# A change to a kernel

A Trainium2 kernel in raw Bass. Each change is traced through the code before it is run; then its result is given, and at the end why.

## The inputs

From the reference program:

~~~python
kernel_name = 'mk_seq_postln_d1_jaxref_r8_6379e1'
_drawn_inputs = setup_inputs
def setup_inputs(seed: int=0):
    np.random.seed(seed)
    _w = jnp.asarray
    def _L0_attn_setup():
        import jax, jax.numpy as jnp
        import numpy as np
        B, S, D_MODEL = (4, 256, 128)
        NUM_HEADS, HEAD_DIM = (16, 64)
        EPS = 1e-06
        key = jax.random.key(seed)
        ks = jax.random.split(key, 6)
        hd = NUM_HEADS * HEAD_DIM
        scale_in = 1.0 / np.sqrt(D_MODEL)
        scale_hd = 1.0 / np.sqrt(hd)
        return {'x': jax.random.normal(ks[0], (B, S, D_MODEL), dtype=jnp.float32), 'w_q': jax.random.normal(ks[1], (D_MODEL, hd), dtype=jnp.float32) * scale_in, 'w_k': jax.random.normal(ks[2], (D_MODEL, hd), dtype=jnp.float32) * scale_in, 'w_v': jax.random.normal(ks[3], (D_MODEL, hd), dtype=jnp.float32) * scale_in, 'w_proj': jax.random.normal(ks[4], (hd, D_MODEL), dtype=jnp.float32) * scale_hd, 'b_proj': jax.random.normal(ks[5], (D_MODEL,), dtype=jnp.float32) * 0.01, 'ln_gamma': jnp.ones((D_MODEL,), dtype=jnp.float32), 'ln_beta': jnp.zeros((D_MODEL,), dtype=jnp.float32)}
    _L0_attn_in = _L0_attn_setup()
    def _L0_ffn_setup():
        import jax, jax.numpy as jnp
        import numpy as np
        DIM = 128
        HIDDEN = 384
        SCALE = 1.0 / 127.0
        def _dequant(w_int, dtype):
            return w_int.astype(dtype) * jnp.asarray(SCALE, dtype)
        key = jax.random.key(seed)
        k_x, k_g, k_u, k_d = jax.random.split(key, 4)
        x = jax.random.normal(k_x, (4, 256, DIM), dtype=jnp.float32)
        w_gate = jax.random.randint(k_g, (HIDDEN, DIM), -127, 128, dtype=jnp.int32)
        w_up = jax.random.randint(k_u, (HIDDEN, DIM), -127, 128, dtype=jnp.int32)
        w_down = jax.random.randint(k_d, (DIM, HIDDEN), -127, 128, dtype=jnp.int32)
        return {'x': x, 'w_gate': w_gate, 'w_up': w_up, 'w_down': w_down}
    _L0_ffn_in = _L0_ffn_setup()
    _d = {'L0_attn_x': _L0_attn_in['x'], 'L0_attn_w_q': _L0_attn_in['w_q'], 'L0_attn_w_k': _L0_attn_in['w_k'], 'L0_attn_w_v': _L0_attn_in['w_v'], 'L0_attn_w_proj': _L0_attn_in['w_proj'], 'L0_attn_b_proj': _L0_attn_in['b_proj'], 'L0_attn_ln_gamma': _L0_attn_in['ln_gamma'], 'L0_attn_ln_beta': _L0_attn_in['ln_beta'], 'L0_ffn_w_gate': _L0_ffn_in['w_gate'], 'L0_ffn_w_up': _L0_ffn_in['w_up'], 'L0_ffn_w_down': _L0_ffn_in['w_down']}
    _x0 = _d['L0_attn_x']
    _d['L0_attn_x'] = jax.random.normal(jax.random.fold_in(jax.random.key(seed), 1), (4, 1024, 128), dtype=_x0.dtype)
    del _x0
    return _d
def setup_inputs(seed=0):
    import zlib
    import numpy as np
    out = dict(_drawn_inputs(seed))
    spreads = {'L0_attn_ln_gamma': (1.0, 0.2), 'L0_attn_ln_beta': (0.0, 0.1)}
    factors = {'L0_attn_b_proj': 6.191}
    for name, (base, spread) in spreads.items():
        noise = np.random.default_rng([zlib.crc32(name.encode()), seed]).standard_normal(out[name].shape)
        drawn = base * np.exp(spread * noise) if base else spread * noise
        out[name] = jnp.asarray(drawn.astype(out[name].dtype))
    for name, factor in factors.items():
        out[name] = (out[name] * factor).astype(out[name].dtype)
    return out
~~~

## The kernel

This version passes the check below. Parts that the changes do not touch are left out, as marked.

~~~python
from contextlib import ExitStack
import concourse.bass as bass
from concourse import mybir
F32 = mybir.dt.float32
F16 = mybir.dt.float16
I32 = mybir.dt.int32
ALU = mybir.AluOpType
ACT = mybir.ActivationFunctionType
AX_X = mybir.AxisListType.X
ROWS = (slice(0, 64), slice(64, 128))
def attention_ffn_program(nc, x, w_q, w_k, w_v, w_proj, b_proj, ln_gamma, ln_beta, w_gate, w_up, w_down, out):
    B, S, D = x.shape
    HD = w_q.shape[1]
    HIDDEN = w_gate.shape[0]
    DH = 64
    T = B * S
    TILES = T // 128
    KT = S // 128
    PB = HD // 128
    PAIRS = B * PB
    HB = HIDDEN // 128
    GROUP = 512
    GT = GROUP // 128
    GROUPS = T // GROUP
    RING = 4
    W_SCALE = 64.0
    Q_SCALE = DH ** -0.5 / W_SCALE
    MAXJ = 2 * KT * 2
    assert D == 128 and S == 1024 and DH * 2 == 128 and PB == 8
    with ExitStack() as ctx:
        def sb(name, shape, dt):
            return ctx.enter_context(nc.sbuf_tensor(name, shape, dt))
        def sem(name):
            return ctx.enter_context(nc.semaphore(name))
# ... lines 35 to 42 left out
        q_hh = [[sb(f"q_hh{s}{h}", [128, S], F16) for h in range(2)] for s in range(2)]
        q_lm = [[sb(f"q_lm{s}{h}", [128, S], F16) for h in range(2)] for s in range(2)]
        k_hl = [[sb(f"k_hl{s}{h}", [128, S], F16) for h in range(2)] for s in range(2)]
        k_h1 = [[sb(f"k_h1{s}{h}", [128, S], F16) for h in range(2)] for s in range(2)]
        v_slot = [sb(f"v_slot{s}", [128, KT, 128], F32) for s in range(2)]
        probs = sb("probs", [128, RING, 2, S], F32)
# ... lines 49 to 53 left out
        tile_max = sb("tile_max", [128, MAXJ // 2, 2], F32)
        max16 = sb("max16", [128, MAXJ // 2], F16)
        max_rows = sb("max_rows", [MAXJ // 2, 128], F16)
        ident = sb("ident", [128, 128], F32)
        neg_ident = sb("neg_ident", [128, 128], F16)
# ... lines 59 to 76 left out
        mean_var = [[sb(f"mean_var{k}{s}", [128, GT, 2], F32) for s in range(2)] for k in range(3)]
        rstd = [[sb(f"rstd{k}{s}", [128, GT], F32) for s in range(2)] for k in range(3)]
        minus_half = sb("minus_half", [128, GT], F32)
        EPS = (1e-6, 1e-5, 1e-5)
        eps_tile = [sb(f"eps_tile{k}", [128, GT], F32) for k in range(3)]
        ps = ctx.enter_context(nc.psum_tensor("ps", [128, 4096], F32))
        score_ps = [ps[:, h * S:(h + 1) * S] for h in range(2)]
        o_ps = ps[:, 2048:3072]
        side = ps[:, 3072:4096]
        side_bank = [ps[:, 3072:3584], ps[:, 3584:4096]]
        gate_ps = ps[:, 0:HB * GROUP]
        up_ps = ps[:, HB * GROUP:2 * HB * GROUP]
        turn_ps, down_ps = side_bank
        x_loaded = [sem(f"x_loaded{b}") for b in range(B)]
        qkv_loaded = sem("qkv_loaded")
        ffn_loaded = sem("ffn_loaded")
        vec_loaded = sem("vec_loaded")
        wp_loaded = sem("wp_loaded")
        made = sem("made")
# ... lines 96 to 114 left out
        k_high = sem("k_high")
        q_low = sem("q_low")
        k_low = sem("k_low")
        q_twin = sem("q_twin")
        k_twin = sem("k_twin")
        v_kept = sem("v_kept")
        max_scores = sem("max_scores")
        row_max = sem("row_max")
        m_joined = sem("m_joined")
        m_turned = sem("m_turned")
        m_rows = sem("m_rows")
        scores = sem("scores")
        exped = sem("exped")
        weighed = sem("weighed")
# ... lines 129 to 131 left out
        sum_kept = sem("sum_kept")
# ... lines 133 to 135 left out
        y_added = sem("y_added")
# ... lines 137 to 150 left out
        downed = sem("downed")
        r2_ready = sem("r2_ready")
        out_ready = sem("out_ready")
        stored = [sem(f"stored{s}") for s in range(2)]
        NSUM = 2 * (KT - 1)
        LAST = PAIRS - 1
        MAX_TILES = {2: (0, 0, 0, 1, 2), 3: (1, 1, 1, 2, 2), 4: (1, 1, 0, 0, 2), 5: (1, 1, 1, 2, 2),
                     6: (1, 1, 1, 2, 2), 7: (1, 1, 1, 1, 0)}
        O_AT = (4, 3)
        O_TILES = 12
        assert sum(map(sum, MAX_TILES.values())) == MAXJ
        block = ctx.enter_context(nc.Block())
        class Pair:
            def __init__(self, eng, i, off):
                self.eng, self.i, self.off, self.kept = eng, i, off, {}
            def times(self, n, more=0):
                if isinstance(self.i, int):
                    return (2 * self.i + self.off) * n + more
                if n not in self.kept:
                    self.kept[n] = self.eng.snap(self.i * (2 * n))
                return self.kept[n] + (self.off * n + more)
            def second(self, n, more=0):
                if isinstance(self.i, int):
                    return (2 * self.i + self.off) // 2 * n + more
                key = ("half", n)
                if key not in self.kept:
                    self.kept[key] = self.eng.snap(self.i * n)
                return self.kept[key] + (self.off // 2 * n + more)
            def batch(self, n, more=0):
                if isinstance(self.i, int):
                    return (2 * self.i + self.off) // PB * n + more
                return self.eng.snap((self.i + self.off // 2) // (PB // 2) * n + more)
            def step(self, by):
                other = Pair(self.eng, self.i, self.off + by)
                other.kept = self.kept
                return other
            def batch_cols(self):
                if isinstance(self.i, int):
                    b = (2 * self.i + self.off) // PB
                    return slice(b * S, (b + 1) * S)
                return bass.ds(self.eng.snap((self.i + self.off // 2) // (PB // 2) * S), S)
            def cols(self):
                if isinstance(self.i, int):
                    g = 2 * self.i + self.off
                    return slice(g * GROUP, (g + 1) * GROUP)
                return bass.ds(self.times(GROUP), GROUP)
            @property
            def early(self):
                return isinstance(self.i, int) and 2 * self.i + self.off < 2
            @property
            def parity(self):
                return self.off % 2
        def over_pairs(eng, pair):
            for k in range(3):
                pair(Pair(eng, k // 2, k % 2), k, False)
            with eng.Fori(1, (PAIRS - 2) // 2) as i:
                kept = {}
                for off in (1, 2):
                    this = Pair(eng, i, off)
                    this.kept = kept
                    pair(this, 2, False)
            pair(Pair(eng, LAST // 2, LAST % 2), 2, True)
        def over_groups(eng, first_norm, second_norm, third_norm):
            def step(i, off, ahead):
                kept = {}
                for work, by in ((first_norm, 2), (second_norm, 1), (third_norm, 0)):
                    if work and by <= ahead:
                        g = Pair(eng, i, off + by)
                        g.kept = kept
                        work(g)
# ... lines 221 to 285 left out
        def _(pool):
# ... lines 287 to 307 left out
            def norm_o(r, first):
                pool.wait_ge(inverted, r.times(KT, KT))
                pool.wait_ge(o_kept, r.times(1, 1))
                if not first:
                    pool.wait_ge(projected, r.times(1))
                pool.tensor_tensor(o_norm[:, :], o_raw[r.parity][:, :], row_inv[:, :], ALU.mult)\
                    .then_inc(o_normed, 1)
            def pair(p, behind, last):
                tot = prob_sum[p.parity]
                for kt in range(1, KT):
                    for h in range(2):
                        pool.wait_ge(exped, p.times(2 * KT, 2 * kt + h + 1))
                        if kt == 1 and behind == 2:
                            pool.wait_ge(sum_spread, p.times(1, -1))
                        if kt == 1:
                            a = probs[:, 0, h, :]
                        else:
                            pool.wait_ge(summed, p.times(NSUM, 2 * (kt - 2) + h + 1))
                            a = tot[:, h, :]
                        pool.tensor_tensor(tot[:, h, :], a, probs[:, kt % RING, h, :], ALU.add).then_inc(summed, 1)
                    if kt == 2 and behind == 2:
                        norm_o(p.step(-2), False)
# ... lines 330 to 333 left out
            def rstd_of(g, k, joined, done):
                s = g.parity
                pool.wait_ge(joined, g.times(1, 1))
                pool.tensor_tensor(rstd[k][s][:, :], mean_var[k][s][:, :, 1], eps_tile[k][:, :], ALU.add)\
                    .then_inc(eps_added[k], 1)
                pool.wait_ge(eps_added[k], g.times(1, 1))
                pool.tensor_tensor(rstd[k][s][:, :], rstd[k][s][:, :], minus_half[:, :], ALU.pow).then_inc(done, 1)
            def first_norm(g):
                rstd_of(g, 0, norm_stats[0], rstd_done[0])
                s = g.parity
                pool.wait_ge(t_ready, g.times(1, 1))
                tiles = t_buf[s].rearrange("p (t d) -> p t d", d=D)
                pool.tensor_tensor(tiles, tiles, gamma_all[:, :].unsqueeze(1).to_broadcast([128, GT, D]), ALU.mult)\
                    .then_inc(gamma_done, 1)
                pool.wait_ge(gamma_done, g.times(1, 1))
                pool.tensor_tensor(r1_buf[s], t_buf[s], x_tok[:, g.cols()], ALU.add).then_inc(r1_ready, 1)
            def second_norm(g):
                rstd_of(g, 1, norm_stats[1], rstd_done[1])
            def third_norm(g):
                rstd_of(g, 2, norm_stats[2], rstd_done[2])
            over_groups(pool, first_norm, second_norm, third_norm)
        @block.scalar
        def _(act):
# ... lines 357 to 367 left out
            for k in range(3):
                act.activation(w_split[:, :, 2 * k, :], w_stage[k].rearrange("p (j n) -> p j n", n=128),
                               ACT.Copy, scale=W_SCALE).then_inc(w_high, 1)
            for b in range(B):
                act.wait_ge(x_turned, b + 1)
                act.activation(x_split[:, b, 0, :], ps[:, b * S:(b + 1) * S], ACT.Copy).then_inc(x_high, 1)
            for k, w_t in enumerate((wg_t, wu_t, wd_t)):
                act.wait_ge(ffn_turned, k + 1)
                act.activation(w_t[:, :, :], ps[:, k * 512:k * 512 + HIDDEN].rearrange("p (j n) -> p j n", n=128),
                               ACT.Copy).then_inc(ffn_kept, 1)
            def keep_q(n):
                act.wait_ge(q_proj, n.times(1, 1))
                for h in range(2):
                    act.activation(q_hh[n.parity][h][ROWS[h], :], side[ROWS[h], :], ACT.Copy, scale=Q_SCALE)\
                       .then_inc(q_high, 1)
            def keep_k(n):
                act.wait_ge(k_proj, n.times(1, 1))
                for h in range(2):
                    act.activation(k_h1[n.parity][h][ROWS[h], :], side[ROWS[h], :], ACT.Copy, scale=1 / W_SCALE)\
                       .then_inc(k_high, 1)
            def keep_v(n):
                act.wait_ge(v_proj, n.times(1, 1))
                act.activation(v_slot[n.parity][:, :, :], side.rearrange("p (t n) -> p t n", n=128), ACT.Copy,
                               scale=1 / W_SCALE).then_inc(v_kept, 1)
            def keep_max_rows(n, first=False):
                act.wait_ge(m_turned, n.times(1, 1))
                if not first:
                    before = n.step(-1)
                    act.wait_ge(m_here[before.parity], before.second(32, 32))
                act.activation(max_rows[:, :], side[0:MAXJ // 2, 0:128], ACT.Copy).then_inc(m_rows, 1)
            def exp(p, kt, h, first):
                j = 2 * kt + h
                act.wait_ge(scores, p.times(2 * KT, j + 1))
                if kt >= RING:
                    act.wait_ge(weighed, p.times(KT, kt - RING + 1))
                    act.wait_ge(summed, p.times(NSUM, 2 * max(kt - RING - 1, 0) + h + 1))
                elif not first:
                    act.wait_ge(weighed, p.times(KT, kt - RING + 1))
                    act.wait_ge(summed, p.times(NSUM, 2 * (kt - RING) + h + 1))
                act.activation(probs[:, kt % RING, h, :], score_ps[h], ACT.Exp).then_inc(exped, 1)
            def keep_o(q, first):
                act.wait_ge(weighed, q.times(KT, KT))
                if not first:
                    act.wait_ge(o_normed, q.times(1, -1))
                act.activation(o_raw[q.parity][:, :], o_ps, ACT.Copy).then_inc(o_kept, 1)
            def keep_sum(q, first):
                act.wait_ge(sum_spread, q.times(1, 1))
                if not first:
                    act.wait_ge(inverted, q.times(KT))
                act.activation(row_sum[:, :], side, ACT.Copy).then_inc(sum_kept, 1)
            start = Pair(act, 0, 0)
            keep_q(start)
            keep_k(start)
            keep_v(start)
            keep_max_rows(start, True)
            def pair(p, behind, last):
                n, q = p.step(1), p.step(-1)
                first = behind == 0
                if not last:
                    keep_q(n)
                if behind:
                    keep_o(q, behind == 1)
                for kt in range(KT):
                    exp(p, kt, 0, first)
                    if kt == 2 and behind:
                        keep_sum(q, behind == 1)
                    exp(p, kt, 1, first)
                    if kt == 0 and not last:
                        keep_k(n)
                    if kt == 1 and not last:
                        keep_v(n)
                if not last:
                    keep_max_rows(n)
            over_pairs(act, pair)
            end = Pair(act, LAST // 2, LAST % 2)
            keep_o(end, False)
            keep_sum(end, False)
            def turn_kept(g):
                act.wait_ge(x1_turned, g.times(1, 1))
                act.activation(x1_t[g.parity], turn_ps, ACT.Copy).then_inc(x1_t_kept, 1)
            def silu(g):
                act.wait_ge(gated, g.times(1, 1))
                act.wait_ge(h_ready, g.times(1))
                act.activation(sil, gate_ps, ACT.Silu).then_inc(silu_done, 1)
            over_groups(act, None, turn_kept, silu)
        @block.tensor
        def _(pe):
            pe.wait_ge(made, 4)
            for b in range(B):
                pe.wait_ge(x_loaded[b], 16)
                for t in range(b * KT, (b + 1) * KT):
                    mm = pe.transpose(ps[:, t * 128:(t + 1) * 128], x_tok[:, t * D:(t + 1) * D], ident[:, :])
                mm.then_inc(x_turned, 1)
            pe.wait_ge(x_high, B)
            pe.wait_ge(x_low, B)
            pe.wait_ge(ffn_cast, 3)
            for k in range(3):
                for j in range(HB):
                    mm = pe.transpose(ps[:, k * 512 + j * 128:k * 512 + (j + 1) * 128],
                                      ffn_f[k][:, j * 128:(j + 1) * 128], ident[:, :])
                mm.then_inc(ffn_turned, 1)
            def project(n, k, done):
                w = w_slot[n.parity]
                for t, (wp, xp) in enumerate(((2 * k, 1), (2 * k + 1, 0), (2 * k, 0))):
                    for c in range(2):
                        mm = pe.matmul(side_bank[c], w[:, wp, :], x_slot[:, xp, c * 512:(c + 1) * 512],
                                       start=t == 0, stop=t == 2)
                mm.then_inc(done, 1)
            def project_q(n, first=False):
                pe.wait_ge(w_here[n.parity], n.second(16, 16))
                pe.wait_ge(x_here, n.batch(16, 16))
                if not first:
                    pe.wait_ge(m_rows, n.times(1))
                project(n, 0, q_proj)
            def project_k(n):
                pe.wait_ge(q_high, n.times(2, 2))
                pe.wait_ge(q_low, n.times(2, 2))
                project(n, 1, k_proj)
            def project_v(n):
                pe.wait_ge(k_high, n.times(2, 2))
                pe.wait_ge(k_low, n.times(2, 2))
                w = w_slot[n.parity]
                for t in range(KT):
                    for i, (wp, xp) in enumerate(((4, 1), (5, 0), (4, 0))):
                        mm = pe.matmul(side[:, t * 128:(t + 1) * 128], x_slot[:, xp, t * 128:(t + 1) * 128],
                                       w[:, wp, :], start=i == 0, stop=i == 2)
                mm.then_inc(v_proj, 1)
            def max_tiles(n, a, b):
                for c in range(a, b):
                    h, qt, half = c // (2 * KT), c // 2 % KT, c % 2
                    if c == 0:
                        pe.wait_ge(q_twin, n.times(2, 2))
                        pe.wait_ge(k_twin, n.times(2, 2))
                    if c >= 2:
                        pe.wait_ge(row_max, n.times(MAXJ, c - 1))
                    pe.matmul(side_bank[c % 2], q_hh[n.parity][h][:, qt * 128:(qt + 1) * 128],
                              k_hl[n.parity][h][:, half * 512:(half + 1) * 512], start=True, stop=True)\
                      .then_inc(max_scores, 1)
            def turn_max(n):
                pe.wait_ge(m_joined, n.times(1, 1))
                pe.matmul(side[0:MAXJ // 2, 0:128], max16[:, :], neg_ident[:, :], start=True, stop=True)\
                  .then_inc(m_turned, 1)
            def score_high(p, kt, h, first):
                j = 2 * kt + h
                if not (first and j < 2):
                    pe.wait_ge(exped, p.times(2 * KT, j - 1))
                s, keys = p.parity, slice(kt * 128, (kt + 1) * 128)
                for c in range(2):
                    pe.matmul(score_ps[h][:, c * 512:(c + 1) * 512], k_hl[s][h][:, keys],
                              q_hh[s][h][:, c * 512:(c + 1) * 512], start=True, stop=False)
            def score_low(p, kt, h):
                s, keys = p.parity, slice(kt * 128, (kt + 1) * 128)
                if kt == 0 and h == 0:
                    pe.wait_ge(m_here[s], p.second(32, 32))
                for c in range(2):
                    mm = pe.matmul(score_ps[h][:, c * 512:(c + 1) * 512], k_h1[s][h][:, keys],
                                   q_lm[s][h][:, c * 512:(c + 1) * 512], start=False, stop=True)
                mm.then_inc(scores, 1)
            def weigh(p, kt, first):
                pe.wait_ge(exped, p.times(2 * KT, 2 * kt + 2))
                if kt == 0:
                    pe.wait_ge(v_kept, p.times(1, 1))
                    if not first:
                        pe.wait_ge(o_kept, p.times(1))
                for c in range(2):
                    for h in range(2):
                        mm = pe.matmul(o_ps[ROWS[h], c * 512:(c + 1) * 512], v_slot[p.parity][:, kt, ROWS[h]],
                                       probs[:, kt % RING, h, c * 512:(c + 1) * 512],
                                       start=kt == 0, stop=kt == KT - 1)
                mm.then_inc(weighed, 1)
            def spread_sum(q):
                pe.wait_ge(summed, q.times(NSUM, NSUM))
                for c in range(2):
                    for h in range(2):
                        mm = pe.matmul(side[ROWS[h], c * 512:(c + 1) * 512], ones64[:, :],
                                       prob_sum[q.parity][:, h, c * 512:(c + 1) * 512], start=True, stop=True)
                mm.then_inc(sum_spread, 1)
            def project_o(q):
                pe.wait_ge(o_normed, q.times(1, 1))
                pe.wait_ge(wp_here[q.parity], q.second(16, 16))
                for t in range(KT):
                    mm = pe.matmul(side[:, t * D:(t + 1) * D], o_norm[:, t * 128:(t + 1) * 128],
                                   wp_slot[q.parity][:, :], start=True, stop=True)
                mm.then_inc(projected, 1)
            start = Pair(pe, 0, 0)
            pe.wait_ge(ffn_kept, 3)
            project_q(start, True)
            project_k(start)
            project_v(start)
            pe.wait_ge(v_kept, 1)
            max_tiles(start, 0, MAXJ)
            turn_max(start)
            pe.wait_ge(padded, 8)
            pe.wait_ge(consts, 1)
            pe.wait_ge(q_low, 2)
            def pair(p, behind, last):
                n, q, r = p.step(1), p.step(-1), p.step(-2)
                first = behind == 0
                c = 0
                for kt in range(KT):
                    score_high(p, kt, 0, first)
                    if kt == 0:
                        score_high(p, kt, 1, first)
                        if not last:
                            project_q(n)
                        if behind:
                            weigh(q, KT - 1, behind == 1)
                        score_low(p, kt, 0)
                        score_low(p, kt, 1)
                        if not last:
                            project_k(n)
                        continue
                    for point in range(5):
                        if point == 1:
                            score_low(p, kt, 0)
                        if point == 2:
                            score_high(p, kt, 1, first)
                        if point == 3:
                            score_low(p, kt, 1)
                        if point == 4:
                            weigh(p, kt - 1, first)
                            if kt == 1 and not last:
                                project_v(n)
                            if kt == KT - 1 and not last:
                                turn_max(n)
                        if kt == 2 and point == 1:
                            if last:
                                pe.wait_ge(m_rows, PAIRS)
                            else:
                                pe.wait_ge(v_kept, n.times(1, 1))
                            if behind:
                                spread_sum(q)
                        if (kt, point) == O_AT and behind == 2:
                            if last:
                                pe.wait_ge(sum_kept, q.times(1, 1))
                            else:
                                pe.wait_ge(row_max, n.times(MAXJ, c))
                            project_o(r)
                        more = MAX_TILES[kt][point] if kt >= 2 and not last else 0
                        if more:
                            if c == 0 and behind:
                                pe.wait_ge(sum_kept, q.times(1, 1))
                            if c == O_TILES and behind == 2:
                                pe.wait_ge(y_added, r.times(1, 1))
                            max_tiles(n, c, c + more)
                            c += more
            over_pairs(pe, pair)
            end = Pair(pe, LAST // 2, LAST % 2)
            before = end.step(-1)
            weigh(end, KT - 1, False)
            pe.wait_ge(y_added, LAST - 1)
            project_o(before)
            pe.wait_ge(y_added, LAST)
            spread_sum(end)
            pe.wait_ge(sum_kept, LAST + 1)
            project_o(end)
            def turn(g):
                pe.wait_ge(x1_ready, g.times(1, 1))
                pe.wait_ge(x1_t_kept, g.times(1))
                for t in range(GT):
                    mm = pe.transpose(turn_ps[:, t * 128:(t + 1) * 128], x1_buf[g.parity][:, t * D:(t + 1) * D],
                                      ident[:, :])
                mm.then_inc(x1_turned, 1)
            def gate_up(g):
                pe.wait_ge(x1_t_kept, g.times(1, 1))
                pe.wait_ge(h_ready, g.times(1))
                for w_t, dst in ((wg_t, gate_ps), (wu_t, up_ps)):
                    for j in range(HB):
                        mm = pe.matmul(dst[:, j * GROUP:(j + 1) * GROUP], w_t[:, j, :], x1_t[g.parity],
                                       start=True, stop=True)
                mm.then_inc(gated, 1)
            def down(g):
                pe.wait_ge(h_ready, g.times(1, 1))
                pe.wait_ge(r2_ready, g.times(1))
                for t in range(GT):
                    for j in range(HB):
                        mm = pe.matmul(down_ps[:, t * D:(t + 1) * D],
                                       h_buf[:, j * GROUP + t * 128:j * GROUP + (t + 1) * 128], wd_t[:, j, :],
                                       start=j == 0, stop=j == HB - 1)
                mm.then_inc(downed, 1)
            def second_norm(g):
                turn(g)
            def third_norm(g):
                gate_up(g)
                down(g)
            pe.wait_ge(y_added, PAIRS)
            over_groups(pe, None, second_norm, third_norm)
        @block.vector
        def _(dve):
            for s in range(2):
                for h in range(2):
                    other = ROWS[1 - h]
                    dve.memset(k_h1[s][h][other, :], 1.0).then_inc(padded, 1)
                    dve.memset(q_lm[s][h][other, :], 0.0).then_inc(padded, 1)
            dve.wait_ge(qkv_loaded, 48)
            for k in range(3):
# ... lines 664 to 673 left out
            for k in range(3):
                dve.tensor_scalar(ffn_f[k], ffn_int[k], 1.0 / 127.0, None, ALU.mult).then_inc(ffn_cast, 1)
            def part_q(n):
                s = n.parity
                dve.wait_ge(q_proj, n.times(1, 1))
                for h in range(2):
                    dve.wait_ge(q_high, n.times(2, h + 1))
                    dve.scalar_tensor_tensor(out=q_lm[s][h][ROWS[h], :], in0=side[ROWS[h], :], scalar=Q_SCALE,
                                             in1=q_hh[s][h][ROWS[h], :], op0=ALU.mult, op1=ALU.subtract)\
                       .then_inc(q_low, 1)
                for h in range(2):
                    dve.tensor_copy(q_hh[s][h][ROWS[1 - h], :], q_hh[s][h][ROWS[h], :]).then_inc(q_twin, 1)
            def part_k(n):
                s = n.parity
                dve.wait_ge(k_proj, n.times(1, 1))
                for h in range(2):
                    dve.wait_ge(k_high, n.times(2, h + 1))
                    dve.scalar_tensor_tensor(out=k_hl[s][h][ROWS[1 - h], :], in0=side[ROWS[h], :],
                                             scalar=1 / W_SCALE, in1=k_h1[s][h][ROWS[h], :], op0=ALU.mult,
                                             op1=ALU.subtract).then_inc(k_low, 1)
                for h in range(2):
                    dve.tensor_copy(k_hl[s][h][ROWS[h], :], k_h1[s][h][ROWS[h], :]).then_inc(k_twin, 1)
            def max_tile(n, c):
                dve.wait_ge(max_scores, n.times(MAXJ, c + 1))
                dve.tensor_reduce(tile_max[:, c // 2, c % 2:c % 2 + 1], side_bank[c % 2], AX_X, ALU.max)\
                   .then_inc(row_max, 1)
            def join_max(n, first=False):
                dve.wait_ge(row_max, n.times(MAXJ, MAXJ))
                if not first:
                    dve.wait_ge(m_turned, n.times(1))
                dve.tensor_tensor(max16[:, :], tile_max[:, :, 0], tile_max[:, :, 1], ALU.max).then_inc(m_joined, 1)
            def invert(q, part, first=False):
                dve.wait_ge(sum_kept, q.times(1, 1))
                if part == 0 and not first:
                    dve.wait_ge(o_normed, q.times(1))
                cols = slice(part * (S // KT), (part + 1) * (S // KT))
                dve.reciprocal(row_inv[:, cols], row_sum[:, cols]).then_inc(inverted, 1)
            def add_y(q):
                dve.wait_ge(projected, q.times(1, 1))
                y = y_tok[:, q.batch_cols()]
                dve.tensor_tensor(y, side, y, ALU.add).then_inc(y_added, 1)
            start = Pair(dve, 0, 0)
            part_q(start)
            part_k(start)
            for c in range(MAXJ):
                max_tile(start, c)
            join_max(start, True)
            dve.wait_ge(y_begun, 2 * B)
            def pair(p, behind, last):
                n, r = p.step(1), p.step(-2)
                for part in range(KT):
                    if behind == 2:
                        invert(r, part, False)
                    if part == 2 and not last:
                        part_q(n)
                    if part == 4 and not last:
                        part_k(n)
                for c in range(MAXJ):
                    if c == O_TILES and behind == 2:
                        add_y(r)
                    if not last:
                        max_tile(n, c)
                if not last:
                    join_max(n)
            over_pairs(dve, pair)
            end = Pair(dve, LAST // 2, LAST % 2)
            for q in (end.step(-1), end):
                for part in range(KT):
                    invert(q, part)
                add_y(q)
            dve.wait_ge(y_added, PAIRS)
            def stats_of(g, k, tiles):
                s = g.parity
                for t in range(GT):
                    dve.bn_stats(parts[k][s][:, t, :], tiles[:, t, :]).then_inc(norm_parts[k], 1)
                for t in range(GT):
                    if t == 0:
                        dve.wait_ge(norm_parts[k], g.times(GT, GT))
                        dve.sem_inc(parts_seen, 1)
                    last = dve.bn_aggr(mean_var[k][s][:, t, :], parts[k][s][:, t, :])
                last.then_inc(norm_stats[k], 1)
            def apply(g, k, dst, tiles, done):
                s = g.parity
                dve.wait_ge(rstd_done[k], g.times(1, 1))
                for t in range(GT):
                    last = dve.tensor_scalar(dst[:, t * D:(t + 1) * D], tiles[:, t, :], mean_var[k][s][:, t, 0:1],
                                             rstd[k][s][:, t:t + 1], ALU.subtract, ALU.mult)
                last.then_inc(done, 1)
            def split_tiles(a):
                return a.rearrange("p (t d) -> p t d", d=D)
            def first_norm(g):
                y = split_tiles(y_tok[:, g.cols()])
                stats_of(g, 0, y)
                apply(g, 0, t_buf[g.parity], y, t_ready)
            def second_norm(g):
                dve.wait_ge(r1_ready, g.times(1, 1))
                r1 = split_tiles(r1_buf[g.parity])
                stats_of(g, 1, r1)
                apply(g, 1, x1_buf[g.parity], r1, x1_ready)
# ... lines 773 to 786 left out
_INS = ['L0_attn_x', 'L0_attn_w_q', 'L0_attn_w_k', 'L0_attn_w_v', 'L0_attn_w_proj', 'L0_attn_b_proj',
        'L0_attn_ln_gamma', 'L0_attn_ln_beta', 'L0_ffn_w_gate', 'L0_ffn_w_up', 'L0_ffn_w_down']
_OUTS = [((4, 1024, 128), 'float32')]
def kernel(**inputs):
# ... lines 791 to 796 left out
    for name in _INS:
        a = _np.ascontiguousarray(inputs[name])
        arrays[f"in_{name}_dram"] = a
        args.append(nc.dram_tensor(f"in_{name}_dram", a.shape, _mybir.dt.from_np(a.dtype), kind="ExternalInput").ap())
    for i, (shape, dtype) in enumerate(_OUTS):
        dt = _mybir.dt.from_np(_np.dtype(dtype))
        args.append(nc.dram_tensor(f"out_{i}_dram", shape, dt, kind="ExternalOutput").ap())
# ... lines 804 to 807 left out
~~~

## The check

Each version is built for the chip and then run in the instruction-level simulator with its race detector on. The run must end, and the outputs must be finite and agree with the reference within bounds. A version can fail by a data race, a semaphore race, a deadlock, NaN or inf, wrong values, a read of memory that it has not written, or a refusal by the build. The simulator fills memory that was never written with NaN and refuses most reads of bytes that still belong to an earlier tile.

## Change 1, to the kernel above

~~~diff
--- before.py
+++ after.py
@@ -80,13 +80,14 @@
         EPS = (1e-6, 1e-5, 1e-5)
         eps_tile = [sb(f"eps_tile{k}", [128, GT], F32) for k in range(3)]
         ps = ctx.enter_context(nc.psum_tensor("ps", [128, 4096], F32))
-        score_ps = [ps[:, h * S:(h + 1) * S] for h in range(2)]
-        o_ps = ps[:, 2048:3072]
-        side = ps[:, 3072:4096]
-        side_bank = [ps[:, 3072:3584], ps[:, 3584:4096]]
+        bank = [ps[:, k * 512:(k + 1) * 512] for k in range(8)]
+        score_bank = bank[0:3]
+        o_ps = ps[:, 3 * 512:5 * 512]
+        side_bank = bank[5:8]
+        side = ps[:, 5 * 512:7 * 512]
         gate_ps = ps[:, 0:HB * GROUP]
         up_ps = ps[:, HB * GROUP:2 * HB * GROUP]
-        turn_ps, down_ps = side_bank
+        turn_ps, down_ps = bank[6:8]
         x_loaded = [sem(f"x_loaded{b}") for b in range(B)]
         qkv_loaded = sem("qkv_loaded")
         ffn_loaded = sem("ffn_loaded")
@@ -154,11 +155,22 @@
         stored = [sem(f"stored{s}") for s in range(2)]
         NSUM = 2 * (KT - 1)
         LAST = PAIRS - 1
-        MAX_TILES = {2: (0, 0, 0, 1, 2), 3: (1, 1, 1, 2, 2), 4: (1, 1, 0, 0, 2), 5: (1, 1, 1, 2, 2),
-                     6: (1, 1, 1, 2, 2), 7: (1, 1, 1, 1, 0)}
-        O_AT = (4, 3)
-        O_TILES = 12
-        assert sum(map(sum, MAX_TILES.values())) == MAXJ
+        MAX_TILES = {2: [2, 2, 2, 0, 1, 2],
+                     3: [0, 1, 2, 0, 1, 2],
+                     4: [2, None, None, 2, 2, 0],
+                     5: [1, 2, 0, 1, 2, 0],
+                     6: [1, 2, 0, 1, 2, 0],
+                     7: [1, 2, 0, 1, None, None]}
+        MAX_BANKS = [b for kt in sorted(MAX_TILES) for b in MAX_TILES[kt] if b is not None]
+        SPREAD_AT = (2, 1)
+        O_AT = (4, 2)
+        O_TILES = sum(b is not None for kt in range(2, 5) for b in MAX_TILES[kt][:6 if kt < 4 else O_AT[1] + 1])
+        TURN_AT = (7, 5)
+        NSC = 4 * KT
+        LAST_USE = [max(k for k in range(NSC) if k % 3 == b) for b in range(3)]
+        assert len(MAX_BANKS) == MAXJ
+        AFTER_SPREAD = next(c for c in range(MAXJ) if MAX_BANKS[c] < 2)
+        AFTER_O = next(c for c in range(O_TILES, MAXJ) if MAX_BANKS[c] < 2)
         block = ctx.enter_context(nc.Block())
         class Pair:
             def __init__(self, eng, i, off):
@@ -316,7 +328,7 @@
                 tot = prob_sum[p.parity]
                 for kt in range(1, KT):
                     for h in range(2):
-                        pool.wait_ge(exped, p.times(2 * KT, 2 * kt + h + 1))
+                        pool.wait_ge(exped, p.times(NSC, 4 * kt + 2 * h + 2))
                         if kt == 1 and behind == 2:
                             pool.wait_ge(sum_spread, p.times(1, -1))
                         if kt == 1:
@@ -380,11 +392,10 @@
                 for h in range(2):
                     act.activation(q_hh[n.parity][h][ROWS[h], :], side[ROWS[h], :], ACT.Copy, scale=Q_SCALE)\
                        .then_inc(q_high, 1)
-            def keep_k(n):
+            def keep_k(n, h):
                 act.wait_ge(k_proj, n.times(1, 1))
-                for h in range(2):
-                    act.activation(k_h1[n.parity][h][ROWS[h], :], side[ROWS[h], :], ACT.Copy, scale=1 / W_SCALE)\
-                       .then_inc(k_high, 1)
+                act.activation(k_h1[n.parity][h][ROWS[h], :], side[ROWS[h], :], ACT.Copy, scale=1 / W_SCALE)\
+                   .then_inc(k_high, 1)
             def keep_v(n):
                 act.wait_ge(v_proj, n.times(1, 1))
                 act.activation(v_slot[n.parity][:, :, :], side.rearrange("p (t n) -> p t n", n=128), ACT.Copy,
@@ -394,17 +405,18 @@
                 if not first:
                     before = n.step(-1)
                     act.wait_ge(m_here[before.parity], before.second(32, 32))
-                act.activation(max_rows[:, :], side[0:MAXJ // 2, 0:128], ACT.Copy).then_inc(m_rows, 1)
-            def exp(p, kt, h, first):
-                j = 2 * kt + h
-                act.wait_ge(scores, p.times(2 * KT, j + 1))
-                if kt >= RING:
+                act.activation(max_rows[:, :], side_bank[2][0:MAXJ // 2, 0:128], ACT.Copy).then_inc(m_rows, 1)
+            def exp(p, kt, j, first):
+                h, c = j // 2, j % 2
+                act.wait_ge(scores, p.times(NSC, 4 * kt + j + 1))
+                if c == 0 and kt >= RING:
                     act.wait_ge(weighed, p.times(KT, kt - RING + 1))
                     act.wait_ge(summed, p.times(NSUM, 2 * max(kt - RING - 1, 0) + h + 1))
-                elif not first:
+                elif c == 0 and not first:
                     act.wait_ge(weighed, p.times(KT, kt - RING + 1))
                     act.wait_ge(summed, p.times(NSUM, 2 * (kt - RING) + h + 1))
-                act.activation(probs[:, kt % RING, h, :], score_ps[h], ACT.Exp).then_inc(exped, 1)
+                act.activation(probs[:, kt % RING, h, c * 512:(c + 1) * 512], score_bank[(4 * kt + j) % 3], ACT.Exp)\
+                   .then_inc(exped, 1)
             def keep_o(q, first):
                 act.wait_ge(weighed, q.times(KT, KT))
                 if not first:
@@ -417,7 +429,8 @@
                 act.activation(row_sum[:, :], side, ACT.Copy).then_inc(sum_kept, 1)
             start = Pair(act, 0, 0)
             keep_q(start)
-            keep_k(start)
+            keep_k(start, 0)
+            keep_k(start, 1)
             keep_v(start)
             keep_max_rows(start, True)
             def pair(p, behind, last):
@@ -425,15 +438,15 @@
                 first = behind == 0
                 if not last:
                     keep_q(n)
-                if behind:
-                    keep_o(q, behind == 1)
                 for kt in range(KT):
-                    exp(p, kt, 0, first)
-                    if kt == 2 and behind:
-                        keep_sum(q, behind == 1)
-                    exp(p, kt, 1, first)
-                    if kt == 0 and not last:
-                        keep_k(n)
+                    for j in range(4):
+                        if kt == 1 and j < 2 and not last:
+                            keep_k(n, j)
+                        if kt == 2 and j == 2 and behind:
+                            keep_sum(q, behind == 1)
+                        exp(p, kt, j, first)
+                    if kt == 0 and behind:
+                        keep_o(q, behind == 1)
                     if kt == 1 and not last:
                         keep_v(n)
                 if not last:
@@ -492,49 +505,48 @@
                         mm = pe.matmul(side[:, t * 128:(t + 1) * 128], x_slot[:, xp, t * 128:(t + 1) * 128],
                                        w[:, wp, :], start=i == 0, stop=i == 2)
                 mm.then_inc(v_proj, 1)
-            def max_tiles(n, a, b):
-                for c in range(a, b):
-                    h, qt, half = c // (2 * KT), c // 2 % KT, c % 2
-                    if c == 0:
-                        pe.wait_ge(q_twin, n.times(2, 2))
-                        pe.wait_ge(k_twin, n.times(2, 2))
-                    if c >= 2:
-                        pe.wait_ge(row_max, n.times(MAXJ, c - 1))
-                    pe.matmul(side_bank[c % 2], q_hh[n.parity][h][:, qt * 128:(qt + 1) * 128],
-                              k_hl[n.parity][h][:, half * 512:(half + 1) * 512], start=True, stop=True)\
-                      .then_inc(max_scores, 1)
+            def max_tile(n, c):
+                h, qt, half = c // (2 * KT), c // 2 % KT, c % 2
+                if c == 0:
+                    pe.wait_ge(q_twin, n.times(2, 2))
+                    pe.wait_ge(k_twin, n.times(2, 2))
+                if MAX_BANKS[c] in MAX_BANKS[:c]:
+                    pe.wait_ge(row_max, n.times(MAXJ, c - MAX_BANKS[:c][::-1].index(MAX_BANKS[c])))
+                pe.matmul(side_bank[MAX_BANKS[c]], q_hh[n.parity][h][:, qt * 128:(qt + 1) * 128],
+                          k_hl[n.parity][h][:, half * 512:(half + 1) * 512], start=True, stop=True)\
+                  .then_inc(max_scores, 1)
             def turn_max(n):
                 pe.wait_ge(m_joined, n.times(1, 1))
-                pe.matmul(side[0:MAXJ // 2, 0:128], max16[:, :], neg_ident[:, :], start=True, stop=True)\
+                pe.matmul(side_bank[2][0:MAXJ // 2, 0:128], max16[:, :], neg_ident[:, :], start=True, stop=True)\
                   .then_inc(m_turned, 1)
-            def score_high(p, kt, h, first):
-                j = 2 * kt + h
-                if not (first and j < 2):
-                    pe.wait_ge(exped, p.times(2 * KT, j - 1))
-                s, keys = p.parity, slice(kt * 128, (kt + 1) * 128)
-                for c in range(2):
-                    pe.matmul(score_ps[h][:, c * 512:(c + 1) * 512], k_hl[s][h][:, keys],
-                              q_hh[s][h][:, c * 512:(c + 1) * 512], start=True, stop=False)
-            def score_low(p, kt, h):
-                s, keys = p.parity, slice(kt * 128, (kt + 1) * 128)
-                if kt == 0 and h == 0:
+            def score_high(p, kt, j, first):
+                k, h, c = 4 * kt + j, j // 2, j % 2
+                if k >= 3:
+                    pe.wait_ge(exped, p.times(NSC, k - 2))
+                elif not first:
+                    pe.wait_ge(exped, p.times(NSC, LAST_USE[k] + 1 - NSC))
+                s = p.parity
+                pe.matmul(score_bank[k % 3], k_hl[s][h][:, kt * 128:(kt + 1) * 128],
+                          q_hh[s][h][:, c * 512:(c + 1) * 512], start=True, stop=False)
+            def score_low(p, kt, j):
+                k, h, c = 4 * kt + j, j // 2, j % 2
+                s = p.parity
+                if k == 0:
                     pe.wait_ge(m_here[s], p.second(32, 32))
-                for c in range(2):
-                    mm = pe.matmul(score_ps[h][:, c * 512:(c + 1) * 512], k_h1[s][h][:, keys],
-                                   q_lm[s][h][:, c * 512:(c + 1) * 512], start=False, stop=True)
-                mm.then_inc(scores, 1)
-            def weigh(p, kt, first):
-                pe.wait_ge(exped, p.times(2 * KT, 2 * kt + 2))
-                if kt == 0:
+                pe.matmul(score_bank[k % 3], k_h1[s][h][:, kt * 128:(kt + 1) * 128],
+                          q_lm[s][h][:, c * 512:(c + 1) * 512], start=False, stop=True).then_inc(scores, 1)
+            def weigh(p, kt, c, first):
+                pe.wait_ge(exped, p.times(NSC, 4 * kt + c + 3))
+                if kt == 0 and c == 0:
                     pe.wait_ge(v_kept, p.times(1, 1))
                     if not first:
                         pe.wait_ge(o_kept, p.times(1))
-                for c in range(2):
-                    for h in range(2):
-                        mm = pe.matmul(o_ps[ROWS[h], c * 512:(c + 1) * 512], v_slot[p.parity][:, kt, ROWS[h]],
-                                       probs[:, kt % RING, h, c * 512:(c + 1) * 512],
-                                       start=kt == 0, stop=kt == KT - 1)
-                mm.then_inc(weighed, 1)
+                for h in range(2):
+                    mm = pe.matmul(o_ps[ROWS[h], c * 512:(c + 1) * 512], v_slot[p.parity][:, kt, ROWS[h]],
+                                   probs[:, kt % RING, h, c * 512:(c + 1) * 512],
+                                   start=kt == 0, stop=kt == KT - 1)
+                if c == 1:
+                    mm.then_inc(weighed, 1)
             def spread_sum(q):
                 pe.wait_ge(summed, q.times(NSUM, NSUM))
                 for c in range(2):
@@ -555,7 +567,8 @@
             project_k(start)
             project_v(start)
             pe.wait_ge(v_kept, 1)
-            max_tiles(start, 0, MAXJ)
+            for c in range(MAXJ):
+                max_tile(start, c)
             turn_max(start)
             pe.wait_ge(padded, 8)
             pe.wait_ge(consts, 1)
@@ -564,57 +577,56 @@
                 n, q, r = p.step(1), p.step(-1), p.step(-2)
                 first = behind == 0
                 c = 0
-                for kt in range(KT):
-                    score_high(p, kt, 0, first)
-                    if kt == 0:
-                        score_high(p, kt, 1, first)
-                        if not last:
-                            project_q(n)
-                        if behind:
-                            weigh(q, KT - 1, behind == 1)
-                        score_low(p, kt, 0)
-                        score_low(p, kt, 1)
-                        if not last:
-                            project_k(n)
-                        continue
-                    for point in range(5):
-                        if point == 1:
-                            score_low(p, kt, 0)
-                        if point == 2:
-                            score_high(p, kt, 1, first)
-                        if point == 3:
-                            score_low(p, kt, 1)
-                        if point == 4:
-                            weigh(p, kt - 1, first)
-                            if kt == 1 and not last:
-                                project_v(n)
-                            if kt == KT - 1 and not last:
-                                turn_max(n)
-                        if kt == 2 and point == 1:
+                for j in (2, 0, 1):
+                    score_high(p, 0, j, first)
+                if not last:
+                    project_q(n)
+                if behind:
+                    weigh(q, KT - 1, 0, behind == 1)
+                    weigh(q, KT - 1, 1, behind == 1)
+                for j in range(3):
+                    score_low(p, 0, j)
+                score_high(p, 0, 3, first)
+                score_low(p, 0, 3)
+                if not last:
+                    project_k(n)
+                for kt in range(1, KT):
+                    for point in range(6):
+                        if point < 4:
+                            score_high(p, kt, point, first)
+                            score_low(p, kt, point)
+                        else:
+                            weigh(p, kt - 1, point - 4, first)
+                        if kt >= 2 and not last and MAX_TILES[kt][point] is not None:
+                            if behind and c == AFTER_SPREAD:
+                                pe.wait_ge(sum_kept, q.times(1, 1))
+                            if not behind and c == AFTER_SPREAD:
+                                pe.wait_ge(v_kept, n.times(1, 1))
+                            if behind == 2 and c == AFTER_O:
+                                pe.wait_ge(y_added, r.times(1, 1))
+                            max_tile(n, c)
+                            c += 1
+                        if (kt, point) == (1, 5) and not last:
+                            project_v(n)
+                        if (kt, point) == SPREAD_AT and behind:
                             if last:
                                 pe.wait_ge(m_rows, PAIRS)
                             else:
                                 pe.wait_ge(v_kept, n.times(1, 1))
-                            if behind:
-                                spread_sum(q)
+                            spread_sum(q)
                         if (kt, point) == O_AT and behind == 2:
                             if last:
                                 pe.wait_ge(sum_kept, q.times(1, 1))
                             else:
                                 pe.wait_ge(row_max, n.times(MAXJ, c))
                             project_o(r)
-                        more = MAX_TILES[kt][point] if kt >= 2 and not last else 0
-                        if more:
-                            if c == 0 and behind:
-                                pe.wait_ge(sum_kept, q.times(1, 1))
-                            if c == O_TILES and behind == 2:
-                                pe.wait_ge(y_added, r.times(1, 1))
-                            max_tiles(n, c, c + more)
-                            c += more
+                        if (kt, point) == TURN_AT and not last:
+                            turn_max(n)
             over_pairs(pe, pair)
             end = Pair(pe, LAST // 2, LAST % 2)
             before = end.step(-1)
-            weigh(end, KT - 1, False)
+            weigh(end, KT - 1, 0, False)
+            weigh(end, KT - 1, 1, False)
             pe.wait_ge(y_added, LAST - 1)
             project_o(before)
             pe.wait_ge(y_added, LAST)
@@ -695,7 +707,7 @@
                     dve.tensor_copy(k_hl[s][h][ROWS[h], :], k_h1[s][h][ROWS[h], :]).then_inc(k_twin, 1)
             def max_tile(n, c):
                 dve.wait_ge(max_scores, n.times(MAXJ, c + 1))
-                dve.tensor_reduce(tile_max[:, c // 2, c % 2:c % 2 + 1], side_bank[c % 2], AX_X, ALU.max)\
+                dve.tensor_reduce(tile_max[:, c // 2, c % 2:c % 2 + 1], side_bank[MAX_BANKS[c]], AX_X, ALU.max)\
                    .then_inc(row_max, 1)
             def join_max(n, first=False):
                 dve.wait_ge(row_max, n.times(MAXJ, MAXJ))
@@ -721,7 +733,7 @@
             dve.wait_ge(y_begun, 2 * B)
             def pair(p, behind, last):
                 n, r = p.step(1), p.step(-2)
-                for part in range(KT):
+                for part in range(5):
                     if behind == 2:
                         invert(r, part, False)
                     if part == 2 and not last:
@@ -733,6 +745,8 @@
                         add_y(r)
                     if not last:
                         max_tile(n, c)
+                    if behind == 2 and c in (1, 3, 5):
+                        invert(r, 5 + c // 2, False)
                 if not last:
                     join_max(n)
             over_pairs(dve, pair)
~~~

### Trace

1. The diff by hunk.
- PSUM views: `score_bank` is banks 0-2, `o_ps` banks 3-4, `side` banks 5-6, `side_bank` banks 5, 6 and 7, `turn_ps, down_ps` banks 6-7.
- Constants: `MAX_TILES` becomes a bank schedule; `MAX_BANKS`, `SPREAD_AT`, `O_AT`, `O_TILES`, `TURN_AT`, `NSC`, `LAST_USE`, `AFTER_SPREAD` and `AFTER_O` are new or changed.
- Pool: the `exped` wait counts in 32 per pair.
- Scalar: `keep_k` takes one h; `exp` works on 512 columns; `keep_max_rows` reads bank 7; `keep_o` moves after the kt 0 exps, and `keep_sum` sits at kt 2, j 2.
- Tensor: `max_tile`, `score_high`, `score_low` and `weigh` are split; the pair body is rewritten.
- Vector: `max_tile` uses `MAX_BANKS`; only five `invert` parts run before the maxima, and parts 5 to 7 follow c = 1, 3, 5.

2. Constants. KT = 8, MAXJ = 32, NSC = 32. The rows of `MAX_TILES` contribute 6, 6, 4, 6, 6, 4 = 32, so the assert holds. `MAX_BANKS` begins 2,2,2,0,1,2, then 0,1,2,0,1,2, then 2,2,2,0. `AFTER_SPREAD` is the first c below bank 2, so c = 3. `O_TILES` is 6 + 6 + 1 = 13. c = 13 and 14 use bank 2 and c = 15 uses bank 0, so `AFTER_O` = 15.

3. PSUM views. Banks 0-2, 3-4 and 5-7 are disjoint in attention. `gate_ps` covers banks 0-2, `up_ps` 3-5, and turn/down take 6 and 7, also disjoint. Each matmul output stays within one 2 KiB bank. The Trainium skill's PSUM page limits one matmul to one bank; 512 F32 columns fill it exactly.

4. Score ring. Is a bank rewritten before its exp has read it? For k >= 3 the wait is `p.times(NSC, k - 2)`: k = 3 needs 1 exp, the one that read bank 0; k = 31 needs 29, and exp index 28 read bank 1. Across pairs `LAST_USE` is 30, 31, 29, giving offsets -1, 0, -2. In order j = 2, 0, 1 these are the last readers of banks 2, 0 and 1. The ring closes.

5. Exp chunks to their consumers. `weigh(p, kt, c)` waits 4kt + c + 3: c = 0 needs j = 0 and 2 (count 3), c = 1 needs j = 1 and 3 (count 4). The pool waits 4kt + 2h + 2: h = 0 needs j = 0, 1. Both match. Overwriting `probs` at kt = 4 is guarded at c == 0 by `weighed` 1 and `summed` h + 1; c = 1 follows in the same queue. Slot 1 at kt = 5 is guarded by the same first addition, which reads slot 1. `weighed` still rises once per kt, at c == 1.

6. Side banks in pair 0. `project_q(n)` waits `m_rows`, `project_k` waits `q_high` and `q_low`, and `project_v` at (1, 5) waits `k_high` and `k_low`. `keep_k` at kt 1, j 0 and 1 runs before exp j 0 and 1, and `k_proj` was issued in kt 0, so no stall forms. Tiles c = 0, 1, 2 use bank 7, whose earlier turned maxima were copied out before `m_rows`. c = 3 writes bank 5 after `pe.wait_ge(v_kept, n.times(1, 1))`. Scalar and vector reads of `side` for q and k overlap only on different halves, because of `q_high` / `k_high` h + 1. Quadrants differ.

7. Reuse of max banks. For c = 1 the reversed index is 0, so `row_max` 1 is awaited; for c = 6 (bank 0, last used at c = 3) the prefix reversed gives index 2, so the wait is 4. Tile 3 has been reduced by then. This is right.

8. Pair 1 (behind 1). `spread_sum(q)` follows point (2, 1). `keep_sum(q, True)` skips the `inverted` wait. The tensor queue at c = 3 waits `sum_kept` 1. Scalar gets there after exp (2, 1), whose score was issued at point 1, and the sum needs pair 0's additions and `v_kept` 3, which scalar's `keep_v(n)` gives after the kt 1 exps. It proceeds.

9. Pair 2 (behind 2, q = 1, r = 0). Does the later placing of the inversions meet a wait of `keep_sum`? Scalar's `keep_sum(q, behind == 1)` has first = False, so it executes `act.wait_ge(inverted, q.times(KT))`, that is `inverted` >= 8. Pairs 0 and 1 make no `invert` call, so the 8 must all come from `invert(r, part)` with r = 0 in pair 2.

10. Vector in pair 2: parts 0 to 4 bring `inverted` to 5. They need `sum_kept` 1, which pair 1 gave. `part_q(n)` and `part_k(n)` also complete from the projections. Then `max_tile(n, 0)`, `max_tile(n, 1)` and `invert(r, 5)` bring it to 6. Next come `max_tile(n, 2)` and `max_tile(n, 3)`; part 6 stands after c = 3. `max_tile(n, 3)` waits `max_scores` at n.times(32, 4) = 100.

11. Tensor in pair 2: c = 0 at (2, 0), c = 1 at (2, 1), then `spread_sum(q)`, c = 2 at (2, 2), so `max_scores` stands at 99. At (2, 3), c == AFTER_SPREAD == 3 and `behind` is true: `pe.wait_ge(sum_kept, q.times(1, 1))`, that is `sum_kept` >= 2, precedes the matmul of tile 3.

12. Does any other increment open the loop? `sum_kept` rises only in `keep_sum`; its second call is the one blocked on `inverted` 8. `inverted` is incremented only in `invert`, on the vector queue, stuck at 6 behind tile 3. The pool cannot help: its `norm_o(p.step(-2), False)` itself waits for `inverted` 8. The printed lines thus give a cycle: scalar awaits inversions 7 and 8, vector awaits tile 3, tensor awaits `sum_kept` 2. The parent ran all eight inversions before any maximum, so this dependency is new.

13. Could a shorter route avoid it? The left-out lines of the scalar and vector blocks are setup before the functions, and pair 2 runs straight-line for k = 2. Nothing printed makes `first` true there. The cycle does not depend on timing.

14. Remaining places. `keep_o` after kt 0: `weigh(q, 7)` has been issued before the pair's first score_low, and `weigh(p, 0)` comes after with the `o_kept` wait, so `o_ps` is safe. `project_o(r)` at (4, 2) waits `row_max` at 13 tiles, and `AFTER_O` = 15 holds banks 5 and 6 until `y_added`. `add_y` on vector at c = 13 follows tile 12. `turn_max` writes bank 7 after `m_joined`. No race was found in what runs before pair 2's stall.

15. Weighing. The one fault is the three-engine cycle in the third pair, certain on every schedule, and no earlier race or bad read appeared in pairs 0 and 1. The forecast is a hang, with scalar at `inverted` >= 8, tensor at `sum_kept` >= 2 and vector at the fourth maximum tile of that pair.

Verdict before the run: it deadlocks (chance of passing: 3 in 100).

### Result

The version deadlocked.

~~~text
DeadlockException: Deadlock detected!
simulate(): machine quiescent with 53 timeline(s) still parked — deadlock:
  core 0 I-1148: parked on SemWait { wait: SyncWait { sync_type: semaphore, id: 149, ant_name: Some("inverted"), wait_mode: sem_ge_imm, wait_value: Some(8), wait_reg: None }, receive_overhead_ns: 8 }
  core 0 I-2625: parked on SemWait { wait: SyncWait { sync_type: semaphore, id: 148, ant_name: Some("sum_kept"), wait_mode: sem_ge_imm, wait_value: Some(2), wait_reg: None }, receive_overhead_ns: 29 }
~~~

## Trying a fix

Step 12 found this cycle. I-1148 is `keep_sum` awaiting `inverted` 8; I-2625 is the tensor wait for `sum_kept` 2 before tile 3. The line `if behind == 2 and c in (1, 3, 5):` is at fault: all eight inversions must precede vector's tile 3.

~~~diff
--- before.py
+++ after.py
@@ -746,6 +746,6 @@
                     if not last:
                         max_tile(n, c)
-                    if behind == 2 and c in (1, 3, 5):
-                        invert(r, 5 + c // 2, False)
+                    if behind == 2 and c < 3:
+                        invert(r, 5 + c, False)
                 if not last:
                     join_max(n)
~~~

Parts 5, 6 and 7 now follow tiles 0, 1 and 2, which use bank 7 and are issued before the `sum_kept` wait. `inverted` reaches 8 without tile 3, so `keep_sum` can run and release the tensor queue. Each part still runs once per pair, in the last pair too. The remaining risk is a race in pairs the first run never reached; the ring, `probs` and side-bank waits recount correctly there. Chance of passing: 88 in 100.

The patched version passed the check.

The run confirms that the cycle is gone and that no race shows in the simulator in later pairs; the patched version was not run on a chip. The patch cures the fault and keeps three inversions deferred, but gives up overlap with tile 3 and later tiles. Part 5 need not have moved. "Each part still runs once per pair" is false: pairs 0 and 1 run no `invert`. No other place needs mending.

## Why change 1 failed

The rule, from the code: each in-order queue must issue an increment before anything that depends on the wait for it. In `keep_sum`, `inverted` guards `row_sum` until vector has read it. The earlier kernel ran all eight inversions before any maximum, which protected that wait.

A chip would hang too (not run): the semaphore waits are the same, and the Trainium skill's page on debugging hangs lists unsatisfiable waits as a usual cause.

The trace in hindsight. The forecast was right. Steps 9 to 12 decided it, and they hold: the recount agrees, and the patched version passed once the inversions no longer stood behind tile 3. One side remark is false: step 13 calls all left-out lines of the scalar and vector blocks setup before the functions, but in the vector block lines 773 to 786 stand after `second_norm`. The cycle needs none of the left-out lines, and that step's conclusion holds. Step 14's `o_ps` and `project_o` arguments, and the score ring of step 4, lie in lines the patched version keeps, and that run passed the race detector; this settles them for the simulator only.

To carry over. When work on one in-order queue is split and part of it moves behind items fed by another engine, list every wait on its semaphore and check that none of those items depends, through another queue, on an instruction that waits for a count which the moved part must supply.
